# A change to a kernel

A Trainium2 kernel in Tile for eight cores. Each change is traced through the code before it is run; then its result is given, and at the end why.

## The reference

~~~python
import numpy as np
import jax
import jax.numpy as jnp
def _softmax(x, axis=-1):
    return jax.nn.softmax(x, axis=axis)
def _gelu(x):
    return jax.nn.gelu(x, approximate=True)
def _silu(x):
    return jax.nn.silu(x)
def _sigmoid(x):
    return jax.nn.sigmoid(x)
def _layernorm(x, axis=-1, eps=1e-5):
    m = jnp.mean(x, axis=axis, keepdims=True)
    v = jnp.var(x, axis=axis, keepdims=True)
    return (x - m) / jnp.sqrt(v + eps)
def _scatter_add(tgt, idx, src, axis=0):
    return tgt.at[idx].add(src)
def _segment_sum(src, seg, n):
    return jax.ops.segment_sum(src, seg, n)
kernel_name = 'mk_conv_seq_d1_conv_nhwc512_d904c1'
def setup_float32(seed: int = 0):
    np.random.seed(seed)
    _w = jnp.asarray
    def _rec_inputs():
        import jax
        import jax.numpy as jnp
        _gk = jax.random.key(0)
        x = 7.22e-05 + 1 * jax.random.normal(jax.random.fold_in(_gk, 1), (16, 32, 32, 512), jnp.float32)
        return x
    x = _rec_inputs()
    def _L0_conv_setup():
        import jax, jax.numpy as jnp
        import numpy as np
        N_HEADS = 8
        GROUPS = 32
        EPS = 1e-06
        def _group_norm(x, scale, bias):
            B, T, C = x.shape
            xg = x.reshape(B, T, GROUPS, C // GROUPS)
            mean = xg.mean(axis=(1, 3), keepdims=True)
            var = xg.var(axis=(1, 3), keepdims=True)
            xg = (xg - mean) * jax.lax.rsqrt(var + EPS)
            return xg.reshape(B, T, C) * scale + bias
        def _qkv_attention(qkv):
            bs, length, width = qkv.shape
            ch = width // (3 * N_HEADS)
            q, k, v = jnp.split(qkv, 3, axis=-1)
            scale = 1.0 / np.sqrt(np.sqrt(ch))
            q = (q * scale).reshape(bs * N_HEADS, length, ch)
            k = (k * scale).reshape(bs * N_HEADS, length, ch)
            v = v.reshape(bs * N_HEADS, length, ch)
            weight = jnp.einsum('btc,bsc->bts', q, k)
            weight = jax.nn.softmax(weight.astype(jnp.float32), axis=-1).astype(qkv.dtype)
            a = jnp.einsum('bts,bsc->btc', weight, v)
            return a.reshape(bs, length, -1)
        key = jax.random.key(0)
        ks = jax.random.split(key, 4)
        B, H, W, C = (16, 32, 32, 512)
        x = jax.random.normal(ks[0], (B, H, W, C), dtype=jnp.float32)
        norm_scale = jnp.ones((C,), dtype=jnp.float32)
        norm_bias = jnp.zeros((C,), dtype=jnp.float32)
        qkv_w = jax.random.normal(ks[1], (C, 3 * C), dtype=jnp.float32) / np.sqrt(C)
        qkv_b = jax.random.normal(ks[2], (3 * C,), dtype=jnp.float32) * 0.02
        proj_w = jax.random.normal(ks[3], (C, C), dtype=jnp.float32) / np.sqrt(C)
        proj_b = jnp.zeros((C,), dtype=jnp.float32)
        return {'x': x, 'norm_scale': norm_scale, 'norm_bias': norm_bias, 'qkv_w': qkv_w, 'qkv_b': qkv_b, 'proj_w': proj_w, 'proj_b': proj_b}
    _L0_conv_all = _L0_conv_setup()
    _L0_conv_in = {k: v for k, v in _L0_conv_all.items() if k in ('norm_scale', 'norm_bias', 'qkv_w', 'qkv_b', 'proj_w', 'proj_b', )}
    del _L0_conv_all
    return {
        "x": x,
        "L0_conv_norm_scale": _L0_conv_in["norm_scale"],
        "L0_conv_norm_bias": _L0_conv_in["norm_bias"],
        "L0_conv_qkv_w": _L0_conv_in["qkv_w"],
        "L0_conv_qkv_b": _L0_conv_in["qkv_b"],
        "L0_conv_proj_w": _L0_conv_in["proj_w"],
        "L0_conv_proj_b": _L0_conv_in["proj_b"],
    }
def reference_float32(x, L0_conv_norm_scale, L0_conv_norm_bias, L0_conv_qkv_w, L0_conv_qkv_b, L0_conv_proj_w, L0_conv_proj_b):
    import jax
    import jax.numpy as jnp
    def _L0_conv_ref(x, norm_scale, norm_bias, qkv_w, qkv_b, proj_w, proj_b):
        import jax, jax.numpy as jnp
        import numpy as np
        N_HEADS = 8
        GROUPS = 32
        EPS = 1e-06
        def _group_norm(x, scale, bias):
            B, T, C = x.shape
            xg = x.reshape(B, T, GROUPS, C // GROUPS)
            mean = xg.mean(axis=(1, 3), keepdims=True)
            var = xg.var(axis=(1, 3), keepdims=True)
            xg = (xg - mean) * jax.lax.rsqrt(var + EPS)
            return xg.reshape(B, T, C) * scale + bias
        def _qkv_attention(qkv):
            bs, length, width = qkv.shape
            ch = width // (3 * N_HEADS)
            q, k, v = jnp.split(qkv, 3, axis=-1)
            scale = 1.0 / np.sqrt(np.sqrt(ch))
            q = (q * scale).reshape(bs * N_HEADS, length, ch)
            k = (k * scale).reshape(bs * N_HEADS, length, ch)
            v = v.reshape(bs * N_HEADS, length, ch)
            weight = jnp.einsum('btc,bsc->bts', q, k)
            weight = jax.nn.softmax(weight.astype(jnp.float32), axis=-1).astype(qkv.dtype)
            a = jnp.einsum('bts,bsc->btc', weight, v)
            return a.reshape(bs, length, -1)
        b = x.shape[0]
        spatial = x.shape[1:-1]
        c = x.shape[-1]
        xf = x.reshape(b, -1, c)
        h = _group_norm(xf, norm_scale, norm_bias)
        qkv = h @ qkv_w + qkv_b
        h = _qkv_attention(qkv)
        h = h @ proj_w + proj_b
        return (xf + h).reshape(b, *spatial, c)
    def _gn(v, G=32, eps=1e-5):
        B_, H_, W_, C_ = v.shape
        g = v.reshape(B_, H_, W_, G, C_ // G)
        m = jnp.mean(g, axis=(1, 2, 4), keepdims=True)
        s = jnp.var(g, axis=(1, 2, 4), keepdims=True)
        return ((g - m) / jnp.sqrt(s + eps)).reshape(v.shape)
    def _ln_c(v, eps=1e-6):
        m = jnp.mean(v, axis=-1, keepdims=True)
        s = jnp.var(v, axis=-1, keepdims=True)
        return (v - m) / jnp.sqrt(s + eps)
    def _ln_t(v, eps=1e-5):
        m = jnp.mean(v, axis=-1, keepdims=True)
        s = jnp.var(v, axis=-1, keepdims=True)
        return (v - m) / jnp.sqrt(s + eps)
    def _to_tokens(v):
        B_, H_, W_, C_ = v.shape
        return v.reshape(B_, H_ * W_, C_)
    def _from_tokens(t, like):
        return t.reshape(like.shape)
    x = _L0_conv_ref(x, L0_conv_norm_scale, L0_conv_norm_bias, L0_conv_qkv_w, L0_conv_qkv_b, L0_conv_proj_w, L0_conv_proj_b)
    return x
_drawn_inputs = setup_float32
def setup_float32(seed=0):
    import zlib
    import numpy as np
    out = dict(_drawn_inputs(seed))
    spreads = {'L0_conv_norm_scale': (1.0, 0.6),
     'L0_conv_norm_bias': (0.0, 0.1),
     'L0_conv_proj_b': (0.0, 0.1)}
    factors = {'L0_conv_qkv_b': 8.0}
    for name, (base, spread) in spreads.items():
        noise = np.random.default_rng([zlib.crc32(name.encode()), seed]).standard_normal(out[name].shape)
        drawn = base * np.exp(spread * noise) if base else spread * noise
        out[name] = jnp.asarray(drawn.astype(out[name].dtype))
    for name, factor in factors.items():
        out[name] = (out[name] * factor).astype(out[name].dtype)
    return out
def setup_inputs():
    return {k: jnp.asarray(v).astype(jnp.bfloat16) for k, v in setup_float32(0).items()}
def reference(**inputs):
    out = reference_float32(**{k: v.astype(jnp.float32) for k, v in inputs.items()})
    return jax.tree.map(lambda v: v.astype(jnp.bfloat16), out)
~~~

## The kernel

This version passes the check below.

~~~python
import numpy as np
from concourse import mybir
from concourse.kernels.custom_comms.operand import get_peer_info
from concourse.libnrt import PhysicalAddress, ArmIdentity
BF = mybir.dt.bfloat16
F32 = mybir.dt.float32
ALU = mybir.AluOpType
ACTF = mybir.ActivationFunctionType
ENG = mybir.EngineType
NH = 16
GP = 2
VW = 66
def input_shard_spec():
    return {"x": (("core_a", "core_b", "hbm"), None, None, None)}
def kernel(tc, ins, outs):
    nc = tc.nc
    x = ins["x"].rearrange("b h w c -> (b h w) c")
    out = outs[0].rearrange("b h w c -> (b h w) c")
    gam, bet = ins["L0_conv_norm_scale"], ins["L0_conv_norm_bias"]
    qkv_w, qkv_b = ins["L0_conv_qkv_w"], ins["L0_conv_qkv_b"]
    proj_w, proj_b = ins["L0_conv_proj_w"], ins["L0_conv_proj_b"]
    stage = nc.dram_tensor("stage", [8, NH, 128, 512], BF)
    with tc.sbuf_pool(name="const", bufs=1) as cp, \
         tc.sbuf_pool(name="work", bufs=3) as wp, \
         tc.psum_pool(name="psS", bufs=3) as psS, \
         tc.psum_pool(name="psA", bufs=1) as psA, \
         tc.psum_pool(name="psM", bufs=1) as psM:
        x_sb = [cp.tile([128, 4, 512], BF, name=f"x{i}") for i in range(4)]
        xb = [cp.tile([128, 512], BF, name=f"xb{i}") for i in range(NH)]
        wq = cp.tile([128, 4, 1536], BF, name="wq")
        wpj = cp.tile([128, 4, 512], BF, name="wpj")
        prow = cp.tile([16, 128], BF, name="prow")
        prm = cp.tile([128, 16], F32, name="prm")
        mhalf = cp.tile([128, 4], F32, name="mhalf")
        ident = cp.tile([128, 128], BF, name="ident")
        gavg = cp.tile([128, 128], F32, name="gavg")
        vb = cp.tile([128, 512], BF, name="vb")
        pb = cp.tile([128, 512], BF, name="pb")
        xT = [cp.tile([128, 4, 1024], BF, name=f"xT{b}") for b in range(2)]
        qd = [cp.tile([128, 4, 8, 128], BF, name=f"qd{g}") for g in range(4)]
        kT = [cp.tile([128, 4, 512], BF, name=f"kT{g}") for g in range(4)]
        v = [cp.tile([128, 8, VW], BF, name=f"v{h}") for h in range(NH)]
        o = [cp.tile([128, 512], BF, name=f"o{h}") for h in range(NH)]
        nc.gpsimd.memset(ident[:], 1.0)
        nc.gpsimd.affine_select(out=ident[:], in_=ident[:], compare_op=ALU.is_equal, fill=0.0, base=0,
                                pattern=[[-1, 128]], channel_multiplier=1)
        nc.gpsimd.memset(gavg[:], 1.0 / 16)
        g3 = gavg[:].rearrange("p (a c) -> p a c", c=16)
        nc.gpsimd.affine_select(out=g3, in_=g3, compare_op=ALU.is_ge, fill=0.0, base=0,
                                pattern=[[-16, 8], [0, 16]], channel_multiplier=1)
        nc.gpsimd.affine_select(out=g3, in_=g3, compare_op=ALU.is_ge, fill=0.0, base=15,
                                pattern=[[16, 8], [0, 16]], channel_multiplier=-1)
        nc.gpsimd.memset(mhalf[:], -0.5)
        for h in range(NH):
            nc.gpsimd.memset(v[h][:, :, 64:66], 1.0)
        xr = x.rearrange("(g t p) c -> g p t c", t=2, p=128)
        for i in range(4):
            nc.sync.dma_start(out=x_sb[i // 2][:, 2 * (i % 2):2 * (i % 2) + 2, :], in_=xr[i])
        nc.scalar.dma_start(out=prow[0:4, :], in_=gam.rearrange("(k p) -> k p", p=128))
        nc.scalar.dma_start(out=prow[4:8, :], in_=bet.rearrange("(k p) -> k p", p=128))
        nc.scalar.dma_start(out=prow[8:16, :], in_=qkv_b[0:1024].rearrange("(k p) -> k p", p=128))
        wr = qkv_w.rearrange("(k p) n -> p k n", p=128)
        nc.sync.dma_start(out=wq[:, :, 512:1024], in_=wr[:, :, 512:1024])
        nc.sync.dma_start(out=wq[:, :, 0:512], in_=wr[:, :, 0:512])
        nc.sync.dma_start(out=wq[:, :, 1024:1536], in_=wr[:, :, 1024:1536])
        nc.sync.dma_start(out=vb[:], in_=qkv_b[1024:1536].partition_broadcast(128))
        for i in range(4, 8):
            nc.sync.dma_start(out=x_sb[i // 2][:, 2 * (i % 2):2 * (i % 2) + 2, :], in_=xr[i])
        nc.sync.dma_start(out=pb[:], in_=proj_b[:].partition_broadcast(128))
        nc.sync.dma_start(out=wpj[:], in_=proj_w.rearrange("(k p) n -> p k n", p=128))
        stats = [cp.tile([128, 4, 4, 6], F32, name=f"st{b}") for b in range(2)]
        def params():
            ps = psM.tile([128, 16], BF, name="M", tag="M")
            nc.tensor.transpose(ps[:], prow[:], ident[0:16, 0:16])
            nc.vector.tensor_copy(prm[:], ps[:])
        def transpose_part(b, i):
            xs = x_sb[2 * b + i // 2]
            ps = psS.tile([128, 4, 256], BF, name="S", tag="S")
            for t in range(2):
                for k in range(4):
                    nc.tensor.transpose(ps[:, k, t * 128:(t + 1) * 128],
                                        xs[:, 2 * (i % 2) + t, k * 128:(k + 1) * 128], ident[:])
            for k in range(4):
                nc.vector.bn_stats(stats[b][:, k, i, :], ps[:, k, :])
            nc.scalar.copy(xT[b][:, :, i * 256:(i + 1) * 256], ps[:])
        def norm_part(b):
            mv = wp.tile([128, 4, 2], F32, name="mv")
            for k in range(4):
                nc.vector.bn_aggr(mv[:, k, :], stats[b][:, k, :, :])
            m2 = wp.tile([128, 4], F32, name="m2")
            nc.vector.tensor_tensor(m2[:], mv[:, :, 0], mv[:, :, 0], ALU.mult)
            nc.vector.tensor_tensor(mv[:, :, 1], mv[:, :, 1], m2[:], ALU.add)
            gp = psM.tile([128, 4, 2], F32, name="M", tag="M")
            nc.tensor.matmul(gp[:], gavg[:], mv[:], start=True, stop=True)
            gs = wp.tile([128, 4, 2], F32, name="gs")
            nc.vector.tensor_copy(gs[:], gp[:])
            var = wp.tile([128, 4], F32, name="var")
            nc.vector.tensor_tensor(var[:], gs[:, :, 0], gs[:, :, 0], ALU.mult)
            nc.vector.tensor_tensor(var[:], gs[:, :, 1], var[:], ALU.subtract)
            nc.vector.tensor_scalar(var[:], var[:], 0.0, 1e-6, ALU.max, ALU.add)
            nc.gpsimd.tensor_tensor(var[:], var[:], mhalf[:], ALU.pow)
            ab = wp.tile([128, 2, 4], F32, name="ab")
            nc.vector.tensor_tensor(ab[:, 0, :], var[:], prm[:, 0:4], ALU.mult)
            nc.vector.tensor_tensor(ab[:, 1, :], gs[:, :, 0], ab[:, 0, :], ALU.mult)
            nc.vector.tensor_tensor(ab[:, 1, :], prm[:, 4:8], ab[:, 1, :], ALU.subtract)
            for t0, t1 in ((0, 128), (128, 1024)) if b == 0 else ((0, 1024),):
                for k in range(4):
                    nc.vector.tensor_scalar(xT[b][:, k, t0:t1], xT[b][:, k, t0:t1], ab[:, 0, k:k + 1],
                                            ab[:, 1, k:k + 1], ALU.mult, ALU.add)
            for h in range(8 * b, 8 * b + 8):
                nc.gpsimd.tensor_tensor(xb[h][:], x_sb[h // 4][:, h % 4, :], pb[:], ALU.add)
        def qk_tile(which, j, h0, n, pool=None):
            b, g = h0 // 8, h0 // 4
            t0, w = (h0 % 8) * 128, n * 128
            ps = (pool or psM).tile([128, 512], F32, name="t", tag="S" if pool else "M")
            col = which * 512 + j * 128
            for k in range(4):
                nc.tensor.matmul(ps[:, 0:w], wq[:, k, col:col + 128], xT[b][:, k, t0:t0 + w],
                                 start=(k == 0), stop=(k == 3))
            bias = prm[:, 8 + which * 4 + j:9 + which * 4 + j]
            l0 = h0 % 4
            if which == 1:
                nc.vector.tensor_scalar(kT[g][:, j, l0 * 128:l0 * 128 + w], ps[:, 0:w], bias, None, ALU.add)
            else:
                pv = ps[:, 0:w].rearrange("p (h t) -> p h t", t=128)
                nc.vector.tensor_scalar(qd[g][:, l0:l0 + n, 2 * j, :], pv, bias, None, ALU.add)
                nc.vector.tensor_copy(qd[g][64:128, l0:l0 + n, 2 * j + 1, :], qd[g][0:64, l0:l0 + n, 2 * j, :])
                nc.vector.tensor_copy(qd[g][0:64, l0:l0 + n, 2 * j + 1, :], qd[g][64:128, l0:l0 + n, 2 * j, :])
        def v_tile(h):
            b, t0 = h // 8, (h % 8) * 128
            ps = psM.tile([128, 512], F32, name="M", tag="M")
            for k in range(4):
                nc.tensor.matmul(ps[:], xT[b][:, k, t0:t0 + 128], wq[:, k, 1024:1536], start=(k == 0), stop=(k == 3))
            nc.vector.tensor_tensor(v[h][:, :, 0:64], ps[:].rearrange("p (a c) -> p a c", c=64),
                                    vb[:].rearrange("p (a c) -> p a c", c=64), ALU.add)
        pt = {}
        sps = {}
        def s_pair(p):
            hh, j = p // 4, p % 4
            h, th = hh // 2, hh % 2
            g, l = h // 4, h % 4
            ps = psS.tile([128, 2, 512], F32, name="S", tag="S")
            for r in range(2):
                nc.tensor.matmul(ps[:, r, :], kT[g][64 * r:64 * r + 64, j, l * 128:(l + 1) * 128],
                                 qd[g][64 * r:64 * r + 64, l, 4 * th:4 * th + 4, :], start=True, stop=True)
            sps[p] = ps
        def exp_pair(p):
            hh, j = p // 4, p % 4
            if j == 0:
                pt[hh] = wp.tile([128, 4, 2, 512], BF, name="pt")
            nc.scalar.activation(pt[hh][:, j, :, :], sps.pop(p)[:], ACTF.Exp, scale=0.125)
        a_t, aT_t = {}, {}
        avp = {}
        def av_pair(p):
            hh, j = p // 4, p % 4
            h, th = hh // 2, hh % 2
            if j == 0:
                avp[hh] = psA.tile([128, 4, 128], F32, name="A", tag="A")
            for r in range(2):
                for tt in range(4):
                    c = (tt ^ r) * 128
                    nc.tensor.matmul(avp[hh][:, tt, 0:65], pt[hh][:, j, r, c:c + 128], v[h][:, 2 * j + r, 0:65],
                                     start=(j == 0 and r == 0 and tt == 0), stop=(j == 3 and r == 1 and tt == 3),
                                     skip_group_check=True)
            if j == 3:
                if th == 0:
                    a_t[h] = wp.tile([128, 8, 64], BF, name="a")
                rz = wp.tile([128, 4, 1], F32, name="rz")
                nc.vector.reciprocal(rz[:], avp[hh][:, :, 64:65])
                nc.vector.tensor_tensor(a_t[h][:, 4 * th:4 * th + 4, :], avp[hh][:, :, 0:64],
                                        rz[:].to_broadcast([128, 4, 64]), ALU.mult)
                avp.pop(hh)
        def tr_tile(h):
            ps = psM.tile([128, 4, 128], BF, name="M", tag="M")
            av = a_t.pop(h)[:].rearrange("p a c -> p (a c)")
            for k in range(4):
                nc.tensor.transpose(ps[:, k, :], av[:, k * 128:(k + 1) * 128], ident[:])
            aT_t[h] = wp.tile([128, 4, 128], BF, name="aT")
            nc.vector.tensor_copy(aT_t[h][:], ps[:])
        def pj_tile(h):
            ps = psM.tile([128, 512], F32, name="M", tag="M")
            at = aT_t.pop(h)
            for k in range(4):
                nc.tensor.matmul(ps[:], at[:, k, :], wpj[:, k, :], start=(k == 0), stop=(k == 3))
            nc.vector.tensor_tensor(o[h][:], ps[:], xb[h][:], ALU.add)
        with tc.manual_schedule(engines={ENG.PE, ENG.Activation, ENG.DVE}):
            for i in range(4):
                transpose_part(0, i)
            params()
            norm_part(0)
            for j in range(4):
                qk_tile(1, j, 0, 1, psS)
                qk_tile(0, j, 0, 1, psS)
            nslots = 128 // GP
            hs = 8 // GP
            fill = [(1, 1.0, v_tile, (0,))]
            for i in range(4):
                fill.append((5 + i, 0.5, transpose_part, (1, i)))
            fill.append((10, 0.1, norm_part, (1,)))
            for n0, n in ((1, 3), (4, 4), (8, 4), (12, 4)):
                for i in range(8):
                    fill.append((n0 * hs - 1 - (8 - i) // 2, n / 4, qk_tile, (1 - i % 2, i // 2, n0, n)))
                for i in range(n):
                    fill.append(((n0 + i) * hs, 1.0, v_tile, (n0 + i,)))
            for h in range(NH):
                fill.append(((h + 1) * hs + 3, 1.0, pj_tile, (h,)))
            fill.sort(key=lambda f: f[0])
            done = 0.0
            tr_ready = {}
            pj_ready = {}
            for slot in range(nslots + 1):
                prs = range(slot * GP, slot * GP + GP) if slot < nslots else ()
                for p in prs:
                    s_pair(p)
                for p in prs:
                    exp_pair(p)
                rate, cum = 0.0, 0.0
                for d, c, f, a in fill:
                    cum += c
                    rate = max(rate, cum / max(1, d - slot + 1))
                work, credit = [], done + rate
                for f in list(fill):
                    if f[2] is pj_tile and pj_ready.get(f[3][0], 1 << 30) > slot:
                        continue
                    if f[0] > slot and credit < 0.5 * f[1]:
                        break
                    fill.remove(f)
                    work.append(f)
                    credit -= f[1]
                done = credit
                if work:
                    f = work.pop(0)
                    f[2](*f[3])
                if slot > 0:
                    for p in range(slot * GP - GP, slot * GP):
                        av_pair(p)
                        if p % 8 == 7:
                            tr_ready[p // 8] = slot + 1
                for f in work:
                    f[2](*f[3])
                for h, s0 in list(tr_ready.items()):
                    if s0 <= slot:
                        tr_tile(h)
                        del tr_ready[h]
                        pj_ready[h] = slot + 1
            for h in tr_ready:
                tr_tile(h)
            for f in fill:
                f[2](*f[3])
        with tc.collective(replica_groups=[list(range(8))], shared_outs=[stage[:]], sems=NH) as cc:
            for arm in tc.SwitchCoreId(engines=[ENG.Pool, ENG.SP]):
                rank = arm.logical % 8
                base = arm.logical - rank
                if rank == 0:
                    cc.wait_entry_barrier(synchronizes=[stage[:]])
                    inc = sum(bin(get_peer_info(_pa(base + r), arm.pa).peer_dma_mask).count("1") for r in range(1, 8))
                    for h in range(NH):
                        nc.sync.dma_start(out=out[h * 128:(h + 1) * 128, :], in_=o[h][:])
                        cc.wait_inc(cc.sems[h], inc, acquire=[stage[:, h]])
                        nc.sync.dma_start(
                            out=out.rearrange("(r h p) c -> r h p c", r=8, p=128)[1:8, h], in_=stage[1:8, h])
                else:
                    peer = get_peer_info(arm.pa, _pa(base))
                    for h in range(NH):
                        cc.remote_dma(stage[rank, h], o[h][:], remote_sem=cc.sems[h], pid=peer.peer_pid,
                                      routing_id=peer.peer_routing_id, dma_engine_mask=peer.peer_dma_mask)
def _pa(logical):
    for k in range(128):
        a = ArmIdentity(k, n=128)
        if a.logical == logical:
            return a.pa
    raise KeyError(logical)
~~~

## The check

Each version is built for the chip and then run in the instruction-level simulator with its race detector on. The run must end, and the outputs must be finite and agree with the reference within bounds. A version can fail by a data race, a semaphore race, a deadlock, NaN or inf, wrong values, a read of memory that it has not written, or a refusal by the build. The simulator fills memory that was never written with NaN and refuses most reads of bytes that still belong to an earlier tile. Tile gives a tile its slot at its first write; tiles of one tag take their slots in the order in which the code first writes them, while other ready work may be reordered; a deadlock over slots is found when the kernel is built. The race detector takes semaphore waits and drains, with what follows from them, as order. Queue order serves between TensorE's matmuls and transposes, except in the row-tile case below; on another engine it does not order a compute instruction's write after an earlier compute instruction's read, whatever the distance. It also counts as data races, when nothing orders them, two engines on one PSUM bank and 32-partition quadrant, reads included; two matmuls from different row tiles of one tiling mode into one bank and quadrant; and two Pool instructions in which different Q7 cores both read or both write the same 16 partitions, the cores being counted from each operand's start partition. A wait on an engine's compute instruction covers its earlier compute instructions. Most reads of SBUF or PSUM bytes last written under another tensor's name are refused, padding included.

## Change 1, to the kernel above

~~~diff
--- before.py
+++ after.py
@@ -8,7 +8,7 @@
 ACTF = mybir.ActivationFunctionType
 ENG = mybir.EngineType
 NH = 16
-GP = 2
+GP = 3
 VW = 66
 def input_shard_spec():
     return {"x": (("core_a", "core_b", "hbm"), None, None, None)}
@@ -33,99 +33,125 @@
         prm = cp.tile([128, 16], F32, name="prm")
         mhalf = cp.tile([128, 4], F32, name="mhalf")
         ident = cp.tile([128, 128], BF, name="ident")
-        gavg = cp.tile([128, 128], F32, name="gavg")
+        ones = cp.tile([128, 2], BF, name="ones")
+        warm = cp.tile([128, 512], BF, name="warm")
+        gavg = [cp.tile([128, 128], F32, name=f"gavg{b}") for b in range(2)]
         vb = cp.tile([128, 512], BF, name="vb")
         pb = cp.tile([128, 512], BF, name="pb")
         xT = [cp.tile([128, 4, 1024], BF, name=f"xT{b}") for b in range(2)]
         qd = [cp.tile([128, 4, 8, 128], BF, name=f"qd{g}") for g in range(4)]
-        kT = [cp.tile([128, 4, 512], BF, name=f"kT{g}") for g in range(4)]
+        kT = [cp.tile([128, 4, 4, 128], BF, name=f"kT{g}") for g in range(4)]
         v = [cp.tile([128, 8, VW], BF, name=f"v{h}") for h in range(NH)]
         o = [cp.tile([128, 512], BF, name=f"o{h}") for h in range(NH)]
-        nc.gpsimd.memset(ident[:], 1.0)
-        nc.gpsimd.affine_select(out=ident[:], in_=ident[:], compare_op=ALU.is_equal, fill=0.0, base=0,
-                                pattern=[[-1, 128]], channel_multiplier=1)
-        nc.gpsimd.memset(gavg[:], 1.0 / 16)
-        g3 = gavg[:].rearrange("p (a c) -> p a c", c=16)
-        nc.gpsimd.affine_select(out=g3, in_=g3, compare_op=ALU.is_ge, fill=0.0, base=0,
-                                pattern=[[-16, 8], [0, 16]], channel_multiplier=1)
-        nc.gpsimd.affine_select(out=g3, in_=g3, compare_op=ALU.is_ge, fill=0.0, base=15,
-                                pattern=[[16, 8], [0, 16]], channel_multiplier=-1)
-        nc.gpsimd.memset(mhalf[:], -0.5)
-        for h in range(NH):
-            nc.gpsimd.memset(v[h][:, :, 64:66], 1.0)
+        rz = cp.tile([128, 2 * NH, 4], F32, name="rz")
+        mv = [cp.tile([128, 4, 2], F32, name=f"mv{b}") for b in range(2)]
+        ab = [cp.tile([128, 2, 4], F32, name=f"ab{b}") for b in range(2)]
+        st1 = cp.tile([128, 4, 4, 6], F32, name="st1")
         xr = x.rearrange("(g t p) c -> g p t c", t=2, p=128)
-        for i in range(4):
-            nc.sync.dma_start(out=x_sb[i // 2][:, 2 * (i % 2):2 * (i % 2) + 2, :], in_=xr[i])
+        def load_x(eng, i):
+            eng.dma_start(out=x_sb[i // 2][:, 2 * (i % 2):2 * (i % 2) + 2, :], in_=xr[i])
+        wr = qkv_w.rearrange("(k p) n -> p k n", p=128)
+        load_x(nc.sync, 0)
+        load_x(nc.scalar, 1)
+        load_x(nc.sync, 2)
+        load_x(nc.scalar, 3)
         nc.scalar.dma_start(out=prow[0:4, :], in_=gam.rearrange("(k p) -> k p", p=128))
         nc.scalar.dma_start(out=prow[4:8, :], in_=bet.rearrange("(k p) -> k p", p=128))
         nc.scalar.dma_start(out=prow[8:16, :], in_=qkv_b[0:1024].rearrange("(k p) -> k p", p=128))
-        wr = qkv_w.rearrange("(k p) n -> p k n", p=128)
+        nc.sync.dma_start(out=wq[:, :, 0:512], in_=wr[:, :, 0:512])
         nc.sync.dma_start(out=wq[:, :, 512:1024], in_=wr[:, :, 512:1024])
-        nc.sync.dma_start(out=wq[:, :, 0:512], in_=wr[:, :, 0:512])
         nc.sync.dma_start(out=wq[:, :, 1024:1536], in_=wr[:, :, 1024:1536])
         nc.sync.dma_start(out=vb[:], in_=qkv_b[1024:1536].partition_broadcast(128))
-        for i in range(4, 8):
-            nc.sync.dma_start(out=x_sb[i // 2][:, 2 * (i % 2):2 * (i % 2) + 2, :], in_=xr[i])
         nc.sync.dma_start(out=pb[:], in_=proj_b[:].partition_broadcast(128))
         nc.sync.dma_start(out=wpj[:], in_=proj_w.rearrange("(k p) n -> p k n", p=128))
-        stats = [cp.tile([128, 4, 4, 6], F32, name=f"st{b}") for b in range(2)]
-        def params():
-            ps = psM.tile([128, 16], BF, name="M", tag="M")
-            nc.tensor.transpose(ps[:], prow[:], ident[0:16, 0:16])
-            nc.vector.tensor_copy(prm[:], ps[:])
-        def transpose_part(b, i):
-            xs = x_sb[2 * b + i // 2]
-            ps = psS.tile([128, 4, 256], BF, name="S", tag="S")
-            for t in range(2):
-                for k in range(4):
-                    nc.tensor.transpose(ps[:, k, t * 128:(t + 1) * 128],
-                                        xs[:, 2 * (i % 2) + t, k * 128:(k + 1) * 128], ident[:])
-            for k in range(4):
-                nc.vector.bn_stats(stats[b][:, k, i, :], ps[:, k, :])
-            nc.scalar.copy(xT[b][:, :, i * 256:(i + 1) * 256], ps[:])
-        def norm_part(b):
-            mv = wp.tile([128, 4, 2], F32, name="mv")
-            for k in range(4):
-                nc.vector.bn_aggr(mv[:, k, :], stats[b][:, k, :, :])
-            m2 = wp.tile([128, 4], F32, name="m2")
-            nc.vector.tensor_tensor(m2[:], mv[:, :, 0], mv[:, :, 0], ALU.mult)
-            nc.vector.tensor_tensor(mv[:, :, 1], mv[:, :, 1], m2[:], ALU.add)
+        for i in range(4, 8):
+            load_x(nc.sync, i)
+        CY = 1.0 / 1.95
+        class Clock:
+            pe, act, dve = 0.0, 0.0, 0.0
+            m_free, a_free = 0.0, 0.0
+            s_free = [0.0, 0.0, 0.0]
+            s_next = 0
+            rows = 128
+        ck = Clock()
+        def pe_run(cost, rows, *after):
+            ck.pe = max(ck.pe, *after) if after else ck.pe
+            if rows != ck.rows:
+                ck.pe += 109
+                ck.rows = rows
+            ck.pe += cost
+        def dve_run(cost):
+            ck.dve = max(ck.dve, ck.pe + 120) + cost
+            return ck.dve + 100
+        def transpose_part(i):
+            ps = psM.tile([128, 4, 128], BF, name="M", tag="M")
+            for k in range(4):
+                nc.tensor.transpose(ps[:, k, :], x_sb[2 + i // 4][:, i % 4, k * 128:(k + 1) * 128], ident[:])
+            nc.vector.tensor_copy(xT[1][:, :, i * 128:(i + 1) * 128], ps[:])
+            pe_run(512 * CY, 128, ck.m_free)
+            ck.m_free = dve_run(400)
+        def stat_part(i):
+            for k in range(2 * (i % 2), 2 * (i % 2) + 2):
+                nc.vector.bn_stats(st1[:, k, i // 2, :], xT[1][:, k, (i // 2) * 256:(i // 2) * 256 + 256])
+            ck.dve += 660
+        def chain(b):
             gp = psM.tile([128, 4, 2], F32, name="M", tag="M")
-            nc.tensor.matmul(gp[:], gavg[:], mv[:], start=True, stop=True)
+            nc.tensor.matmul(gp[:], gavg[b][:], mv[b][:], start=True, stop=True)
             gs = wp.tile([128, 4, 2], F32, name="gs")
             nc.vector.tensor_copy(gs[:], gp[:])
             var = wp.tile([128, 4], F32, name="var")
-            nc.vector.tensor_tensor(var[:], gs[:, :, 0], gs[:, :, 0], ALU.mult)
-            nc.vector.tensor_tensor(var[:], gs[:, :, 1], var[:], ALU.subtract)
-            nc.vector.tensor_scalar(var[:], var[:], 0.0, 1e-6, ALU.max, ALU.add)
+            mg = wp.tile([128, 4], F32, name="mg")
+            nc.vector.scalar_tensor_tensor(var[:], gs[:, :, 0], -1.0, gs[:, :, 0], ALU.mult, ALU.mult)
+            nc.vector.scalar_tensor_tensor(var[:], gs[:, :, 1], 1e-6, var[:], ALU.add, ALU.add)
+            nc.vector.tensor_scalar(var[:], var[:], 1e-6, None, ALU.max)
             nc.gpsimd.tensor_tensor(var[:], var[:], mhalf[:], ALU.pow)
-            ab = wp.tile([128, 2, 4], F32, name="ab")
-            nc.vector.tensor_tensor(ab[:, 0, :], var[:], prm[:, 0:4], ALU.mult)
-            nc.vector.tensor_tensor(ab[:, 1, :], gs[:, :, 0], ab[:, 0, :], ALU.mult)
-            nc.vector.tensor_tensor(ab[:, 1, :], prm[:, 4:8], ab[:, 1, :], ALU.subtract)
-            for t0, t1 in ((0, 128), (128, 1024)) if b == 0 else ((0, 1024),):
-                for k in range(4):
-                    nc.vector.tensor_scalar(xT[b][:, k, t0:t1], xT[b][:, k, t0:t1], ab[:, 0, k:k + 1],
-                                            ab[:, 1, k:k + 1], ALU.mult, ALU.add)
-            for h in range(8 * b, 8 * b + 8):
-                nc.gpsimd.tensor_tensor(xb[h][:], x_sb[h // 4][:, h % 4, :], pb[:], ALU.add)
-        def qk_tile(which, j, h0, n, pool=None):
-            b, g = h0 // 8, h0 // 4
+            nc.vector.tensor_tensor(mg[:], gs[:, :, 0], prm[:, 0:4], ALU.mult)
+            nc.vector.tensor_tensor(ab[b][:, 0, :], var[:], prm[:, 0:4], ALU.mult)
+            nc.vector.tensor_tensor(mg[:], mg[:], var[:], ALU.mult)
+            nc.vector.tensor_tensor(ab[b][:, 1, :], prm[:, 4:8], mg[:], ALU.subtract)
+        def chain1():
+            for k in range(4):
+                nc.vector.bn_aggr(mv[1][:, k, :], st1[:, k, :, :])
+            m2 = wp.tile([128, 4], F32, name="m2")
+            nc.vector.tensor_tensor(m2[:], mv[1][:, :, 0], mv[1][:, :, 0], ALU.mult)
+            nc.vector.tensor_tensor(mv[1][:, :, 1], mv[1][:, :, 1], m2[:], ALU.add)
+            chain(1)
+            pe_run(300, 128, ck.m_free)
+            ck.m_free = dve_run(300)
+            ck.dve += 2500
+        def normalise(b, k, t0, t1):
+            nc.vector.tensor_scalar(xT[b][:, k, t0:t1], xT[b][:, k, t0:t1], ab[b][:, 0, k:k + 1],
+                                    ab[b][:, 1, k:k + 1], ALU.mult, ALU.add)
+            ck.dve += 100 + (t1 - t0) * 0.3
+        def qk_evac(which, j, h0, n, pv):
+            bias = prm[:, 8 + which * 4 + j:9 + which * 4 + j]
+            g, l0 = h0 // 4, h0 % 4
+            if which == 1:
+                nc.vector.tensor_scalar(kT[g][:, j, l0:l0 + n, :], pv, bias, None, ALU.add)
+            else:
+                nc.vector.tensor_scalar(qd[g][:, l0:l0 + n, 2 * j, :], pv, bias, None, ALU.add)
+        def q_swap(j0, nj, h0, n):
+            g, l0 = h0 // 4, h0 % 4
+            q5 = qd[g][:].rearrange("p h (j r) t -> p h j r t", r=2)
+            for d, s in ((64, 0), (0, 64)):
+                if n == 1:
+                    nc.vector.tensor_copy(q5[d:d + 64, l0, j0:j0 + nj, 1, :], q5[s:s + 64, l0, j0:j0 + nj, 0, :])
+                else:
+                    nc.vector.tensor_copy(q5[d:d + 64, l0:l0 + n, j0, 1, :], q5[s:s + 64, l0:l0 + n, j0, 0, :])
+        def qk_tile(which, j, h0, n):
+            b = h0 // 8
             t0, w = (h0 % 8) * 128, n * 128
-            ps = (pool or psM).tile([128, 512], F32, name="t", tag="S" if pool else "M")
+            ps = psM.tile([128, 512], F32, name="M", tag="M")
             col = which * 512 + j * 128
             for k in range(4):
                 nc.tensor.matmul(ps[:, 0:w], wq[:, k, col:col + 128], xT[b][:, k, t0:t0 + w],
                                  start=(k == 0), stop=(k == 3))
-            bias = prm[:, 8 + which * 4 + j:9 + which * 4 + j]
-            l0 = h0 % 4
-            if which == 1:
-                nc.vector.tensor_scalar(kT[g][:, j, l0 * 128:l0 * 128 + w], ps[:, 0:w], bias, None, ALU.add)
-            else:
-                pv = ps[:, 0:w].rearrange("p (h t) -> p h t", t=128)
-                nc.vector.tensor_scalar(qd[g][:, l0:l0 + n, 2 * j, :], pv, bias, None, ALU.add)
-                nc.vector.tensor_copy(qd[g][64:128, l0:l0 + n, 2 * j + 1, :], qd[g][0:64, l0:l0 + n, 2 * j, :])
-                nc.vector.tensor_copy(qd[g][0:64, l0:l0 + n, 2 * j + 1, :], qd[g][64:128, l0:l0 + n, 2 * j, :])
+            qk_evac(which, j, h0, n, ps[:, 0:w].rearrange("p (h t) -> p h t", t=128))
+            pe_run(4 * w * CY, 128, ck.m_free)
+            ck.m_free = dve_run(100 + w * 1.05)
+            if which == 0:
+                q_swap(j, 1, h0, n)
+                ck.dve += 2 * (80 + w * 0.3)
         def v_tile(h):
             b, t0 = h // 8, (h % 8) * 128
             ps = psM.tile([128, 512], F32, name="M", tag="M")
@@ -133,27 +159,32 @@
                 nc.tensor.matmul(ps[:], xT[b][:, k, t0:t0 + 128], wq[:, k, 1024:1536], start=(k == 0), stop=(k == 3))
             nc.vector.tensor_tensor(v[h][:, :, 0:64], ps[:].rearrange("p (a c) -> p a c", c=64),
                                     vb[:].rearrange("p (a c) -> p a c", c=64), ALU.add)
-        pt = {}
-        sps = {}
+            pe_run(2048 * CY, 128, ck.m_free)
+            ck.m_free = dve_run(640)
+        pt, sps, exp_done = {}, {}, {}
         def s_pair(p):
             hh, j = p // 4, p % 4
             h, th = hh // 2, hh % 2
             g, l = h // 4, h % 4
             ps = psS.tile([128, 2, 512], F32, name="S", tag="S")
             for r in range(2):
-                nc.tensor.matmul(ps[:, r, :], kT[g][64 * r:64 * r + 64, j, l * 128:(l + 1) * 128],
+                nc.tensor.matmul(ps[:, r, :], kT[g][64 * r:64 * r + 64, j, l, :],
                                  qd[g][64 * r:64 * r + 64, l, 4 * th:4 * th + 4, :], start=True, stop=True)
-            sps[p] = ps
-        def exp_pair(p):
-            hh, j = p // 4, p % 4
             if j == 0:
                 pt[hh] = wp.tile([128, 4, 2, 512], BF, name="pt")
-            nc.scalar.activation(pt[hh][:, j, :, :], sps.pop(p)[:], ACTF.Exp, scale=0.125)
-        a_t, aT_t = {}, {}
-        avp = {}
+            nc.scalar.activation(pt[hh][:, j, :, :], ps[:], ACTF.Exp, scale=0.125)
+            pe_run(512 * CY, 64, ck.s_free[ck.s_next])
+            ck.act = max(ck.act, ck.pe + 120) + 930
+            exp_done[p] = ck.s_free[ck.s_next] = ck.act + 100
+            ck.s_next = (ck.s_next + 1) % 3
+        a_t, aT_t, avp = {}, {}, {}
+        tr_ready, pj_ready = {}, {}
+        def av_at(p):
+            return max(exp_done[p], ck.a_free if p % 4 == 0 else 0)
         def av_pair(p):
             hh, j = p // 4, p % 4
             h, th = hh // 2, hh % 2
+            pe_run(520 * CY, 128, av_at(p))
             if j == 0:
                 avp[hh] = psA.tile([128, 4, 128], F32, name="A", tag="A")
             for r in range(2):
@@ -165,88 +196,168 @@
             if j == 3:
                 if th == 0:
                     a_t[h] = wp.tile([128, 8, 64], BF, name="a")
-                rz = wp.tile([128, 4, 1], F32, name="rz")
-                nc.vector.reciprocal(rz[:], avp[hh][:, :, 64:65])
+                nc.vector.reciprocal(rz[:, hh, :].unsqueeze(2), avp[hh][:, :, 64:65])
                 nc.vector.tensor_tensor(a_t[h][:, 4 * th:4 * th + 4, :], avp[hh][:, :, 0:64],
-                                        rz[:].to_broadcast([128, 4, 64]), ALU.mult)
+                                        rz[:, hh, :].unsqueeze(2).to_broadcast([128, 4, 64]), ALU.mult)
                 avp.pop(hh)
+                ck.a_free = dve_run(750)
+                if th == 1:
+                    tr_ready[h] = ck.a_free
         def tr_tile(h):
+            pe_run(512 * CY, 128, ck.m_free, tr_ready[h])
             ps = psM.tile([128, 4, 128], BF, name="M", tag="M")
             av = a_t.pop(h)[:].rearrange("p a c -> p (a c)")
             for k in range(4):
                 nc.tensor.transpose(ps[:, k, :], av[:, k * 128:(k + 1) * 128], ident[:])
             aT_t[h] = wp.tile([128, 4, 128], BF, name="aT")
             nc.vector.tensor_copy(aT_t[h][:], ps[:])
+            ck.m_free = pj_ready[h] = dve_run(400)
         def pj_tile(h):
+            pe_run(2048 * CY, 128, ck.m_free, pj_ready[h])
             ps = psM.tile([128, 512], F32, name="M", tag="M")
             at = aT_t.pop(h)
             for k in range(4):
                 nc.tensor.matmul(ps[:], at[:, k, :], wpj[:, k, :], start=(k == 0), stop=(k == 3))
             nc.vector.tensor_tensor(o[h][:], ps[:], xb[h][:], ALU.add)
-        with tc.manual_schedule(engines={ENG.PE, ENG.Activation, ENG.DVE}):
+            ck.m_free = dve_run(640)
+        def xb_tile(h):
+            nc.gpsimd.tensor_tensor(xb[h][:], x_sb[h // 4][:, h % 4, :], pb[:], ALU.add)
+        with tc.manual_schedule(engines={ENG.PE, ENG.Activation, ENG.DVE, ENG.Pool}):
+            nc.vector.memset(warm[:], 0.0)
+            nc.vector.memset(ones[:], 1.0)
+            nc.scalar.activation(warm[:, 0:1], ones[:, 0:1], ACTF.Exp)
+            nc.gpsimd.memset(ident[:], 1.0)
+            nc.gpsimd.affine_select(out=ident[:], in_=ident[:], compare_op=ALU.is_equal, fill=0.0, base=0,
+                                    pattern=[[-1, 128]], channel_multiplier=1)
+            for b, n in ((0, 16 * 1024.0), (1, 16.0)):
+                nc.gpsimd.memset(gavg[b][:], 1.0 / n)
+                g3 = gavg[b][:].rearrange("p (a c) -> p a c", c=16)
+                nc.gpsimd.affine_select(out=g3, in_=g3, compare_op=ALU.is_ge, fill=0.0, base=0,
+                                        pattern=[[-16, 8], [0, 16]], channel_multiplier=1)
+                nc.gpsimd.affine_select(out=g3, in_=g3, compare_op=ALU.is_ge, fill=0.0, base=15,
+                                        pattern=[[16, 8], [0, 16]], channel_multiplier=-1)
+            nc.gpsimd.memset(mhalf[:], -0.5)
+            for h in range(8):
+                nc.gpsimd.memset(v[h][:, :, 64:66], 1.0)
+            wps = psA.tile([128, 512], F32, name="wps", tag="A")
+            for i in range(6):
+                nc.tensor.matmul(wps[:], warm[:, 0:128], warm[:], start=True, stop=True)
+            gram = psS.tile([128, 2, 512], F32, name="gram", tag="S")
+            tps = [psS.tile([128, 2, 4, 256], BF, name=f"tps{i}", tag="S") for i in range(2)]
             for i in range(4):
-                transpose_part(0, i)
-            params()
-            norm_part(0)
+                for t in range(2):
+                    tb = 2 * i + t
+                    for k in range(4):
+                        xk = x_sb[i // 2][:, tb % 4, k * 128:(k + 1) * 128]
+                        nc.tensor.matmul(gram[:, 0, k * 128:(k + 1) * 128], xk, xk, start=(tb == 0 and k == 0),
+                                         stop=(tb == 7 and k == 3), skip_group_check=True)
+                        nc.tensor.matmul(gram[:, 1, k:k + 1], xk, ones[:, 0:1], start=(tb == 0 and k == 0),
+                                         stop=(tb == 7 and k == 3), skip_group_check=True)
+                if i < 3:
+                    tr_x0(nc, tps, x_sb, ident, i)
+                    nc.scalar.copy(xT[0][:, :, i * 256:(i + 1) * 256], tps[i // 2][:, i % 2, :, :])
+                if i == 2:
+                    ps = psM.tile([128, 16], BF, name="M", tag="M")
+                    nc.tensor.transpose(ps[:], prow[:], ident[0:16, 0:16])
+                    nc.vector.tensor_copy(prm[:], ps[:])
+            tr_x0(nc, tps, x_sb, ident, 3)
+            dscr = wp.tile([128, 4, 128], BF, name="dscr")
+            for k in range(4):
+                nc.vector.scalar_tensor_tensor(dscr[:, k, :], gram[:, 0, k * 128:(k + 1) * 128], 1.0, ident[:],
+                                               ALU.mult, ALU.mult, accum_out=mv[0][:, k, 1:2])
+            nc.vector.tensor_copy(mv[0][:, :, 0], gram[:, 1, 0:4])
+            nc.scalar.copy(xT[0][:, :, 768:1024], tps[1][:, 1, :, :])
+            chain(0)
+            for k in range(4):
+                normalise(0, k, 0, 128)
+            qk0 = psS.tile([128, 2, 4, 128], F32, name="qk0", tag="S")
+            for w in range(2):
+                for j in range(4):
+                    for k in range(4):
+                        nc.tensor.matmul(qk0[:, w, j, :], wq[:, k, w * 512 + j * 128:w * 512 + j * 128 + 128],
+                                         xT[0][:, k, 0:128], start=(j == 0 and k == 0), stop=(j == 3 and k == 3),
+                                         skip_group_check=True)
             for j in range(4):
-                qk_tile(1, j, 0, 1, psS)
-                qk_tile(0, j, 0, 1, psS)
-            nslots = 128 // GP
-            hs = 8 // GP
-            fill = [(1, 1.0, v_tile, (0,))]
-            for i in range(4):
-                fill.append((5 + i, 0.5, transpose_part, (1, i)))
-            fill.append((10, 0.1, norm_part, (1,)))
+                qk_evac(0, j, 0, 1, qk0[:, 0, j:j + 1, :])
+                nc.scalar.activation(kT[0][:, j, 0, :], qk0[:, 1, j, :], ACTF.Identity, bias=prm[:, 12 + j:13 + j])
+            q_swap(0, 2, 0, 1)
+            q_swap(2, 2, 0, 1)
+            for k in range(4):
+                normalise(0, k, 128, 1024)
+            for f in range(0, 3):
+                xb_tile(f)
+            ck.pe = ck.act = ck.dve = 0.0
+            fill = [(1, 1050, v_tile, (0,))]
+            for i in range(8):
+                fill.append((16 + 3 * i, 263, transpose_part, (i,)))
+                if i % 2:
+                    for z in (0, 1):
+                        fill.append((17 + 3 * i + z, 20, stat_part, (i - 1 + z,)))
+            fill.append((46, 300, chain1, ()))
+            for k in range(4):
+                fill.append((48 + 2 * k, 20, normalise, (1, k, 0, 1024)))
             for n0, n in ((1, 3), (4, 4), (8, 4), (12, 4)):
                 for i in range(8):
-                    fill.append((n0 * hs - 1 - (8 - i) // 2, n / 4, qk_tile, (1 - i % 2, i // 2, n0, n)))
+                    fill.append((n0 * 8 - 2 * (7 - i), n * 263, qk_tile, (1 - i % 2, i // 2, n0, n)))
                 for i in range(n):
-                    fill.append(((n0 + i) * hs, 1.0, v_tile, (n0 + i,)))
+                    fill.append(((n0 + i) * 8 + 2, 1050, v_tile, (n0 + i,)))
             for h in range(NH):
-                fill.append(((h + 1) * hs + 3, 1.0, pj_tile, (h,)))
+                fill.append(((h + 1) * 8 + 5, 263, tr_tile, (h,)))
+                fill.append(((h + 1) * 8 + 10, 1050, pj_tile, (h,)))
             fill.sort(key=lambda f: f[0])
-            done = 0.0
-            tr_ready = {}
-            pj_ready = {}
-            for slot in range(nslots + 1):
-                prs = range(slot * GP, slot * GP + GP) if slot < nslots else ()
-                for p in prs:
+            fill_xb = list(range(3, NH))
+            def ready(f):
+                if f[2] is tr_tile:
+                    return tr_ready.get(f[3][0], 1e18)
+                if f[2] is pj_tile:
+                    return pj_ready.get(f[3][0], 1e18)
+                return 0.0
+            credit = 0.0
+            avq = []
+            for p0 in range(0, 128 + GP, GP):
+                new = range(p0, min(128, p0 + GP))
+                must = [f for f in fill if f[0] <= p0 + GP - 1 and f[2] not in (tr_tile, pj_tile, v_tile)]
+                for f in must:
+                    fill.remove(f)
+                    credit -= f[1]
+                    f[2](*f[3])
+                for p in new:
                     s_pair(p)
-                for p in prs:
-                    exp_pair(p)
+                if fill_xb and p0 % 2:
+                    xb_tile(fill_xb.pop(0))
+                if p0 == 3:
+                    for h in range(8, NH):
+                        nc.gpsimd.memset(v[h][:, :, 64:66], 1.0)
                 rate, cum = 0.0, 0.0
-                for d, c, f, a in fill:
-                    cum += c
-                    rate = max(rate, cum / max(1, d - slot + 1))
-                work, credit = [], done + rate
-                for f in list(fill):
-                    if f[2] is pj_tile and pj_ready.get(f[3][0], 1 << 30) > slot:
-                        continue
-                    if f[0] > slot and credit < 0.5 * f[1]:
+                for f in fill:
+                    cum += f[1]
+                    rate = max(rate, cum / max(1, f[0] - p0))
+                credit = min(credit, 1000) + rate * GP
+                while True:
+                    cand = None
+                    if fill and credit > 0.4 * fill[0][1] or p0 >= 128:
+                        for f in fill:
+                            at = max(ck.m_free, ready(f))
+                            if at < 1e17 and (cand is None or at < cand[0] - 1):
+                                cand = (at, f)
+                                if at <= ck.pe:
+                                    break
+                    av = None
+                    if avq:
+                        av = av_at(avq[0])
+                        need = [f for f in fill if f[2] is v_tile and f[3][0] == avq[0] // 8]
+                        if need:
+                            cand, av = (ck.m_free, need[0]), None
+                    if cand and (cand[0] <= ck.pe or av is None or cand[0] < av - 1):
+                        fill.remove(cand[1])
+                        credit -= cand[1][1]
+                        cand[1][2](*cand[1][3])
+                    elif av is not None:
+                        av_pair(avq.pop(0))
+                    else:
                         break
-                    fill.remove(f)
-                    work.append(f)
-                    credit -= f[1]
-                done = credit
-                if work:
-                    f = work.pop(0)
-                    f[2](*f[3])
-                if slot > 0:
-                    for p in range(slot * GP - GP, slot * GP):
-                        av_pair(p)
-                        if p % 8 == 7:
-                            tr_ready[p // 8] = slot + 1
-                for f in work:
-                    f[2](*f[3])
-                for h, s0 in list(tr_ready.items()):
-                    if s0 <= slot:
-                        tr_tile(h)
-                        del tr_ready[h]
-                        pj_ready[h] = slot + 1
-            for h in tr_ready:
-                tr_tile(h)
-            for f in fill:
-                f[2](*f[3])
+                avq += list(new)
+            assert not fill and not avq
         with tc.collective(replica_groups=[list(range(8))], shared_outs=[stage[:]], sems=NH) as cc:
             for arm in tc.SwitchCoreId(engines=[ENG.Pool, ENG.SP]):
                 rank = arm.logical % 8
@@ -264,6 +375,11 @@
                     for h in range(NH):
                         cc.remote_dma(stage[rank, h], o[h][:], remote_sem=cc.sems[h], pid=peer.peer_pid,
                                       routing_id=peer.peer_routing_id, dma_engine_mask=peer.peer_dma_mask)
+def tr_x0(nc, tps, x_sb, ident, i):
+    for t in range(2):
+        for k in range(4):
+            nc.tensor.transpose(tps[i // 2][:, i % 2, k, t * 128:(t + 1) * 128],
+                                x_sb[i // 2][:, 2 * (i % 2) + t, k * 128:(k + 1) * 128], ident[:])
 def _pa(logical):
     for k in range(128):
         a = ArmIdentity(k, n=128)
~~~

### Trace

1. The diff, in order.
   - `GP` goes from 2 to 3.
   - New `cp` tiles: `ones`, `warm`, two `gavg`, `rz`, `mv`, `ab`, `st1`. `kT` becomes [128,4,4,128].
   - Loads are split over the SP and ACT queues.
   - A `Clock` estimates engine times while the code is generated.
   - Batch 0 statistics come from a Gram matrix (`gram`, tag S), and `tps` tiles (tag S) hold the transposes. Batch 1 uses `transpose_part`, `stat_part`, `chain1` and `normalise` as fill work.
   - `qk0` (tag S) gives the first head's q and k.
   - `s_pair` absorbs the exponential, and `rz` is indexed by `hh`.
   - Pool joins the manual schedule. The fill list has new deadlines and a new selection loop.

2. PSUM space. psS holds three tiles of 4096 bytes, which is 6 banks; psA and psM add one each, total 8. `tps` is [2,4,256] bf16: 4096 bytes, with each `i % 2` half one bank. `gram` and `qk0` are two banks each. It fits. In SBUF the big new tiles are `warm` (1 KiB), `dscr` (3 KiB), a second `gavg` (512 bytes) and `rz` (512 bytes). Growth is small.

3. Accumulation in `gram`. Does one column group clear another? `start=(tb == 0 and k == 0)` is the only start in each of the two banks. Later columns find their bits clear and overwrite, then add, as the Trainium skill's PSUM page states for disjoint columns. The transposes between them go to other banks. `qk0` follows the same pattern per `w`. The sums hold.

4. Slots of tag S. First writes are `gram`, `tps0`, `tps1`, then `qk0`. `qk0` needs a slot released, and `gram` has its last reads in the four `scalar_tensor_tensor` and the `tensor_copy`, issued before `chain(0)`. No instruction in front of them waits on `qk0`. Slots for pairs 0, 1 and 2 come from `gram`, `tps1` and `qk0`, whose readers all precede. No cycle appears.

5. Bank conflicts. ACT copies one half of `tps` while PE writes the other: separate banks. DVE reads `qk0[:, 0]` and ACT reads `qk0[:, 1]`: again separate banks. In `s_pair`, the row tiles r=0 and r=1 write different banks of one tile. Closed.

6. Batch 0 numbers. The diagonal of `gram` gives the sum of squares over 1024 tokens; column sums come from `ones`. `gavg[0]` holds 1/(16*1024), so `gs` is mean and mean square. `chain` forms -mean², adds meansq + 1e-6, floors at 1e-6, and applies the power -0.5. `ab[:,1]` is beta - mean*gamma*rstd. These agree with the reference. `warm[:, 0:1]` becomes e, finite, and `wps` is never read.

7. Layouts. `qk0` with w=0 uses columns 0..511, which is q, with bias `prm[:, 8+j]`; w=1 is k, with bias `prm[:, 12 + j]`. `q_swap(0, 2, 0, 1)` and `q_swap(2, 2, 0, 1)` cover j=0..3. `rz[:, hh, :]` has 32 rows for hh 0..31. These fit.

8. Pairs and `avq`. p0 runs 0, 3, ..., 126, 129. The inner loop breaks only with no available `av` and no candidate, so `avq` empties each trip; `pt` needs about two live tiles of three. A missing v is forced through `need`. `xb_tile(h)` is issued at p0 = 6h-15 for h≥3: h=3 at 3 and h=15 at 75, before the matching `pj_tile`. `v[8..15]` gets its ones at p0=3, before any use. Closed.

9. Are q and k issued before `s_pair` needs them? Deadlines are `n0 * 8 - 2 * (7 - i)`. For n0=1 the last is 8; at p0=6 `must` takes all with deadline ≤ 8. For n0=4 the last is 32, taken at p0=30; n0=8, 64 at p0=63; n0=12, 96 at p0=96 (≤98). All precede their scores.

10. Is batch 1 normalised before those same q and k tiles read it? `fill.append((48 + 2 * k, 20, normalise, (1, k, 0, 1024)))` gives deadlines 48, 50, 52, 54 for k=0..3. For n0=8 the `qk_tile` deadlines start at 64-14=50: i=0 at 50, i=1 at 52, i=2 at 54. The sort is stable and `normalise` is appended first. The order is N0(48), N1(50), qk i=0 (50), N2(52), qk i=1 (52), N3(54), qk i=2 (54).

11. Could the selection loop move N2 and N3 ahead? `must` walks the sorted list. In the credit loop `ready` returns 0.0 for everything but `tr_tile` and `pj_tile`, so `at` is `ck.m_free` for all these items; a later one replaces the candidate only with `at < cand[0] - 1`. The earliest in the list wins, so relative order holds. The `need` branch moves only `v_tile`. Nothing reverses the pair.

12. What then reads what? `qk_tile(1, 0, 8, 4)` multiplies `xT[1][:, k, t0:t0 + w]` for all k=0..3. With N0 and N1 issued, k=2 and k=3 hold raw transposed x. Next `qk_tile(0, 0, 8, 4)` reads k=3 raw. Tile orders by program order, so the later `normalise` waits for the matmul's read; there is no race, and every byte was written by `transpose_part`. The result is finite: K for j=0 of blocks 8..11 lacks gamma, beta and the rstd/mean on half its channels, and Q for j=0 on a quarter.

13. Is the difference small? The norm scale is drawn as exp(0.6*noise), so raw x in place of normalised x misses factors often 0.5 to 2. Two of eight key chunks and two of eight query chunks in four of sixteen blocks per core carry it, and their scores enter an exponential. The effect reaches the outputs of those blocks through softmax and projection; the residual x dilutes it.

14. The remaining places. `stat_part` pairs come after both transposes (17+3i and 18+3i after 16+3i). `chain1` at 46 follows the last statistic at 39. V for block 8 has deadline 66, after all normalises. At p0=129 the list drains, since `tr_tile` makes `pj_ready` finite. These close.

15. Weighing. No race, slot cycle or illegal operand was found. The one fault is deterministic: two q/k tiles of blocks 8..11 are computed before channels 256..511 (k) and 384..511 (q) of batch 1 are normalised. The forecast is finite wrong values, with only the unstated bounds leaving room for a pass.

Verdict before the run: it gives wrong values (chance of passing: 8 in 100).

### Result

The version gave wrong values.

~~~text
AssertionError: relative error 8.766882e-02 > 2e-2
assert 0.08766881865579983 < 0.02
~~~

## Trying a fix

Steps 10 to 12 of the trace found this fault: `normalise` for k=2 and k=3 has deadlines 52 and 54, behind `qk_tile(1, 0, 8, 4)` at 50 and `qk_tile(0, 0, 8, 4)` at 52. The relative error 8.766882e-02, above 2e-2, fits those raw channels. All four must sort before 50.

~~~diff
--- before.py
+++ after.py
@@ -296,5 +296,5 @@
             fill.append((46, 300, chain1, ()))
             for k in range(4):
-                fill.append((48 + 2 * k, 20, normalise, (1, k, 0, 1024)))
+                fill.append((46 + k, 20, normalise, (1, k, 0, 1024)))
             for n0, n in ((1, 3), (4, 4), (8, 4), (12, 4)):
                 for i in range(8):
~~~

The deadlines become 46 to 49. The stable sort keeps `chain1`, appended first at 46, ahead of k=0, and every reader of `xT[1]` in `qk_tile` and `v_tile` starts at 50 or later. No tile or byte is added. The changed deadlines shift the credits and the `Clock` a little, which could reorder `tr_tile` or `pj_tile` against the slots of `a`. This looks small. Chance of passing: 88 in 100.

The patched version passed the check.

The run confirms that the patch cures the fault; the patched version was not run on a chip. It gives up the two-pair spacing of the `normalise` items and makes them due two to five pairs earlier. One statement needs correcting. `normalise` for k=2 is not behind `qk_tile(0, 0, 8, 4)`: both are at 52 and it was appended first. "All four must sort before 50" holds for the sorted order; by the stable sort a deadline of 50 would also do.

## Why change 1 failed

The rule comes from the printed code. `fill.sort(key=lambda f: f[0])` is a stable sort, and Tile takes the program order it leaves as the dataflow, so a matmul issued before an in-place rewrite reads the old values.

Before the change, `norm_part(1)` was one item at 10 that rewrote all four k, while the first `n0` = 8 `qk_tile` stood at 27. A chip running the failing program would be harmed too, since the code itself fixes the wrong order; not run.

The trace in hindsight. The cause was reached as well as the outcome. Steps 10, 11 and 12 decided it and hold: the sorted order, the selection loop that cannot reverse it, and the raw channels followed into the matmuls. The doubt left in steps 13 and 15, whether the residual would dilute the error below an unprinted bound, is settled by the failing run. Step 13's size was an estimate. The pass of the patched version, which changes only the four `normalise` deadlines, bears out step 15 in naming one fault.

To carry over. When work is ordered by deadlines in a stable sort, and one item rewrites a buffer in place slice by slice, check in the merged order that each slice's rewrite comes before the first item that reads that slice rewritten; ties go by the order of appending.
